# A change to a kernel

A Trainium2 kernel in raw Bass. Each change is traced through the code before it is run; then its result is given, and at the end why.

## The inputs

From the reference program:

~~~python
kernel_name = 'mk_flamingo_gated_d2_seqx_r8_696e46'
~~~

The reference program's inputs, by name, type and shape:

~~~text
x: float32 [4, 256, 256]
ctx_1024: float32 [4, 256, 128]
g_xattn: float32 [2]
g_ffn: float32 [2]
L0_xattn_Wq: float32 [128, 128]
L0_xattn_bq: float32 [128]
L0_xattn_Wk: float32 [128, 128]
L0_xattn_bk: float32 [128]
L0_ffn_w_gate_up: float32 [2048, 256]
L0_ffn_w_proj: float32 [256, 1024]
L1_xattn_in_proj_w: float32 [256, 128]
L1_xattn_conv_w: float32 [256, 4]
L1_xattn_conv_b: float32 [256]
L1_xattn_x_proj_w: float32 [40, 256]
L1_xattn_dt_proj_w: float32 [256, 8]
L1_xattn_dt_proj_b: float32 [256]
L1_xattn_A_log: float32 [256, 16]
L1_xattn_D: float32 [256]
L1_ffn_router_weight: float32 [256, 64]
L1_ffn_gate_proj: float32 [64, 256, 96]
L1_ffn_up_proj: float32 [64, 256, 96]
L1_ffn_down_proj: float32 [64, 96, 256]
~~~

## The kernel

This version passes the check below. Parts that the changes do not touch are left out, as marked.

~~~python
from contextlib import ExitStack
import numpy as np
import concourse.bass as bass
from concourse import mybir
ALU = mybir.AluOpType
ACT = mybir.ActivationFunctionType
AX = mybir.AxisListType
F32 = mybir.dt.float32
BF16 = mybir.dt.bfloat16
F16 = mybir.dt.float16
F32R = mybir.dt.float32r
I16 = mybir.dt.int16
I32 = mybir.dt.int32
P = 128
B, L, D, C = 4, 256, 256, 128
TOK = B * L
NT = TOK // P
# ... lines 18 to 22 left out
E, I, TOPK, CAP = 64, 96, 8, 128
HI, LO = 16, 8
assert CAP == P == HI * LO
GE = 8
GROUPS = ((0, 2), (2, E // GE))
FIRST = GROUPS[0][1] * GE
AT_ONCE = 1
RING = 16
PRE = 16
NX = 8
ROUNDS = E // NX
TAKEN = -3.0e38
LN_EPS = 1e-5
RMS_EPS = float(np.finfo(np.float32).eps)
# ... lines 37 to 42 stand in the diff
B_ROW = 32
PHASES = 4
STEPS = PHASES * DS
UNITS = STEPS // 4
ON_DVE = tuple(f for f in range(UNITS) if f % 4)
PAIRS = STEPS // 2
def part(ap, *dims, offset=0):
    return bass.AP(tensor=ap.tensor, offset=ap.offset + offset, ap=[list(ap.ap[0])] + [list(d) for d in dims])
def load_of_C(q):
    return q % (DS // 2) + (DS // 2) * (q // DS)
def silus_before(f):
    return sum(1 if g in ON_DVE else 2 for g in range(f))
class Semaphores:
    def __init__(self, sem):
# ... lines 57 to 81 left out
        self.cb_out = sem("cb_out")
# ... lines 83 to 110 left out
        self.m_ye = sem("m_ye")
# ... lines 112 to 156 left out
        self.ss_ps = sem("ss_ps")
        self.wpT_sb = sem("wpT_sb")
        self.y2_sb = sem("y2_sb")
        self.x3_ps = sem("x3_ps")
        self.x3_sb = sem("x3_sb")
        self.lg_ps = sem("lg_ps")
        self.pos_ps = sem("pos_ps")
        self.oh_ok = sem("oh_ok")
        self.tab_ps = sem("tab_ps")
        self.diag_ok = sem("diag_ok")
        self.idx_ps = sem("idx_ps")
        self.idx_step = sem("idx_step")
        self.m_xT_ps = sem("m_xT_ps")
# ... lines 170 to 175 stand in the diff
        self.coef_ok = sem("coef_ok")
        self.x2_sb = sem("x2_sb")
        self.r_top = sem("r_top")
        self.r_rep = sem("r_rep")
        self.r_slot = sem("r_slot")
        self.cb_sum = sem("cb_sum")
def build(nc, x, ctx_in, g_xattn, g_ffn, Wq, bq, Wk, bk, w_gate_up, w_proj, in_proj_w, conv_w, conv_b,
          x_proj_w, dt_proj_w, dt_proj_b, A_log, D_skip, router_w, gate_proj, up_proj, down_proj, out):
    with ExitStack() as stack:
        def sb(name, shape, dt=F32):
            return stack.enter_context(nc.sbuf_tensor(name, shape, dt))
        def sem(name):
            return stack.enter_context(nc.semaphore(name))
        bank = [stack.enter_context(nc.psum_tensor(f"bank{i}", [P, 512], F32)) for i in range(8)]
        bc_rows = nc.dram_tensor("bc_rows", [2 * DS, TOK], F32, kind="Internal").ap()
        routed = nc.dram_tensor("routed", [TOK, XW], F32, kind="Internal").ap()
        sums = nc.dram_tensor("sums", [NACC * AROWS, D], F32, kind="Internal").ap()
        x_res = sb("x_res", [P, NT, D])
# ... lines 194 to 204 left out
        tg = sb("tg", [P, 4])
# ... lines 206 to 228 left out
        wpT = sb("wpT", [P, HC, D])
# ... lines 230 to 236 left out
        ARENA = RING * (2 * 2 * I + D)
# ... lines 238 to 241 left out
        NQ = 16 * D + 2 * H
# ... lines 243 to 250 left out
        q_cols = (slice(0, 16 * D), slice(16 * D, NQ))
# ... lines 252 to 255 left out
        q_groups = (slice(0, 16 * D // GROUP), slice(16 * D // GROUP, NG))
# ... lines 257 to 268 left out
        ident = sb("ident", [P, P])
# ... lines 270 to 287 left out
        zero_f = sb("zero_f", [P, D])
# ... lines 289 to 291 left out
        d0, u0, s0 = delta[:, 0, 0:1], du[:, 0, 0:1], xs[:, 0, 0, :].bitcast(F32)
# ... lines 293 to 302 left out
        diag = part(s0, (GE * LO, GE), (GE, LO), (1, GE), offset=NT * E)
        rd = sb("rd", [P, GE, LO])
        lexp = part(s0, (1, GE * P // 2), offset=2 * NT * E).bitcast(F16).rearrange("p (g h l) -> p g h l", g=GE, h=HI)
        row1 = sb("row1", [P, E])
        fix = sb("fix", [P, E])
        row_i = sb("row_i", [P, E], I32)
        tok_i = sb("tok_i", [P, E], I32)
        xe = part(ssm_flat, (XW, NX), (1, XW))
        xeT = part(ssm_flat, (D, 2), (1, D), offset=2560)
        sg = part(ssm_flat, (P, 2), (1, I), offset=3072)
        hh = part(ssm_flat, (P, 2), (1, I), offset=3584)
        hhT = part(ssm_flat, (P, 2), (1, P), offset=4096)
        ye = part(ssm_flat, (D, NX), (1, D), offset=4608)
# ... lines 316 to 321 stand in the diff
        def of_gate():
            return bank[1][:, 0:I]
        def of_up():
            return bank[1][:, I:2 * I]
        def of_hidden():
            return bank[2][0:I, 0:P]
        def of_result():
            return bank[3][:, 0:D]
        def y_of(c, h):
            return bank[((0, 3), (6, 7))[c][h]][:, :]
        def x3_of(j):
            return bank[(5, 4, 0, 3)[j // 2]][:, (j % 2) * D:(j % 2) * D + D]
        tiles = "p a (b d) -> p (a b) d"
        acc_rows = [v.rearrange(tiles, d=D) for v in (delta[:, :, :], du[:, :, :], u[:, :, :], Bbc)]
        res = xnT[:, :, :].rearrange(tiles, d=D)
# ... lines 337 to 344 left out
        m_scatter = {k: sem(f"m_scatter{k}") for k in range(NX) if k not in ON_PE}
        ld_comb = [sem(f"ld_comb{k}") for k in range(4 * NACC)]
        block = stack.enter_context(nc.Block())
        halves = range(2)
        xn = [xw[:, j, 0:D] for j in range(NT)]
        def of_step(k):
            phase, n = k // DS, k % DS
            th, h = phase // 2, phase % 2
            return th, h, n, slice(th * 512, th * 512 + 512)
        @block.sync
        def _(sp):
            sp.dma_start(ctx_sb[:, :, :], ctx_in.rearrange("b (h p) c -> p (b h) c", p=P)).then_inc(s.ld_ctx, 16)
            sp.dma_start(w_small[:, :, :], in_proj_w.rearrange("(h p) d -> p h d", p=P)).then_inc(s.ld_inproj, 16)
            sp.dma_start(x_res[:, :, :], x.rearrange("b (h p) d -> p (b h) d", p=P)).then_inc(s.ld_x, 16)
            sp.dma_start(wq_sb[:, 0, :], Wq).then_inc(s.ld_wqk, 16)
            sp.dma_start(wq_sb[:, 1, :], Wk).then_inc(s.ld_wqk, 16)
            sp.dma_start(q_raw[:, 0:16 * D].rearrange("p (c d) -> p c d", d=D),
                         w_gate_up.rearrange("(c p) d -> p c d", p=P)).then_inc(s.ld_quant, 16)
            sp.dma_start(q_raw[:, 16 * D:NQ].rearrange("p (c d) -> p c d", d=H),
# ... lines 364 to 366 left out
            sp.dma_start(sums.rearrange("(p r) d -> p r d", p=P),
                         part(zero_f[:, :], (0, NACC * AROWS // P), (1, D))).then_inc(s.zfill, 16)
# ... lines 369 to 413 left out
            for c in range(2):
                t = slice(4 * c, 4 * c + 4)
                rows = routed.rearrange("(p j) n -> p j n", p=P)[:, t]
                sp.wait_ge(s.xn_sb, 2 * NT + 4 * c + 4)
                sp.dma_start(rows[:, :, 0:D], xw[:, t, 0:D]).then_inc(s.ld_routed, 16)
                sp.wait_ge(s.r_w, 2 * c + 2)
                sp.dma_start(rows[:, :, D:XW], xw[:, t, D:XW]).then_inc(s.ld_routed, 16)
            for k in range(2):
                sp.wait_ge(ld_moe[k], 48 * PRE // 4)
            sp.sem_inc(s.moe_ready, PRE // 2 - 1)
            with sp.Fori(PRE // 4, E // 4) as i:
                for b in range(2):
                    sp.wait_ge(s.m_y_ps, i * 4 + (2 * b + 2 - RING))
                    moe_load(b, i * 4 + 2 * b)
                    if b == 0:
                        sp.wait_ge(ld_moe[1], i * 48)
                    else:
                        sp.wait_ge(ld_moe[0], i * 48 + 48)
                    sp.sem_inc(s.moe_ready, 1)
            sp.wait_ge(ld_moe[1], 48 * (E // 4))
            sp.sem_inc(s.moe_ready, 1)
            def sum_load(a, t, done):
# ... lines 436 to 444 stand in the diff
                sp.wait_ge(s.cb_out, q + 1)
                sp.dma_start(out[q].rearrange("(h p) d -> p h d", p=P), res[:, 2 * q:2 * q + 2, :]).then_inc(s.st_out, 16)
            sp.wait_ge(s.st_out, 16 * B)
            sp.wait_ge(s.st_bc, 32)
            sp.wait_ge(s.zfill, 16)
        @block.gpsimd
        def _(pool):
            pool.memset(ident[:, :], 0.0).then_inc(s.c_fix, 1)
            pool.memset(ones_b[:, :], 1.0).then_inc(s.c_fix, 1)
            pool.memset(ones_f[:, :], 1.0).then_inc(s.c_fix, 1)
            pool.memset(mhalf[:, :], -0.5).then_inc(s.c_fix, 1)
            pool.memset(mean_f[:, :], 1.0 / D).then_inc(s.c_fix, 1)
            pool.wait_ge(s.c_fix, 5)
            pool.affine_select(out=ident[:, :], in_=ident[:, :], compare_op=ALU.not_equal, fill=1.0, base=0,
# ... lines 459 to 462 left out
            pool.tensor_copy(ident_b[:, :], ident[:, :]).then_inc(s.c_ident, 1)
# ... lines 464 to 468 left out
            others = [k for k in range(NX) if k not in ON_PE]
            for k in range(NX):
                plane = others.index(k) % NACC if k in others else 0
                pool.iota(part(sum_base[:, 0:1], (NX, ROUNDS), offset=k), [[0, ROUNDS]],
# ... lines 473 to 478 left out
            def ln_rstd(n, chunks=(0, 1)):
                for c in chunks:
                    t = slice(4 * c, 4 * c + 4)
                    pool.wait_ge(s.ln_stats, 16 * n - 8 + 8 * c)
                    pool.tensor_single_scalar(rstd[:, t], mv[:, t, 1], LN_EPS, op=ALU.add).then_inc(s.ln_v, 1)
# ... lines 484 to 490 left out
            def rest_of_du(h, t):
                pool.wait_ge(s.delta_sb, 2)
                pool.wait_ge(s.u_sb, 2)
                pool.tensor_tensor(du[:, h, t], delta[:, h, t], u[:, h, t], ALU.mult).then_inc(s.du_sb, 1)
            def rest_low(k):
                kc, c = k % 2, slice((k // 2) * 512, (k // 2) * 512 + 512)
# ... lines 497 to 500 left out
            def product(q):
# ... lines 502 to 507 left out
                pool.tensor_tensor(prod[:, a:b, :], hs[:, a:b, :], C_all[:, 2 * (q % 8):2 * (q % 8) + 2, :], ALU.mult).then_inc(s.prod_ok, 1)
            def pool_hidden(f):
# ... lines 510 to 513 left out
                pool.tensor_tensor(hT[f % 2], gate_sb, up_sb, ALU.mult).then_inc(s.h_ok, 1)
            def add_square(f):
                pool.wait_ge(s.hsq_ok, f + 1)
                pool.wait_ge(s.acc_ok, f + 2)
                pool.tensor_tensor(acc_sq[:, f // 8, :], acc_sq[:, f // 8, :], hsq[f % 2], ALU.add).then_inc(s.acc_ok, 1)
# ... lines 519 to 521 left out
            for f in range(UNITS - 1):
# ... lines 523 to 534 left out
                if f == 1:
                    rest_of_du(1, slice(0, TOK))
                if f == 2:
                    rest_of_du(0, slice(512, TOK))
# ... lines 539 to 543 left out
            def weights(c):
                t = slice(4 * c, 4 * c + 4)
                pool.wait_ge(s.r_mask, c + 1)
                pool.wait_ge(s.r_exp, 4 * c + 4)
                pool.tensor_tensor(xw[:, t, D:XW], prob[:, t, :], mask_b[:, t, :], ALU.mult).then_inc(s.r_w, 1)
            def share(c):
                t = slice(4 * c, 4 * c + 4)
                pool.wait_ge(s.r_w, 2 * c + 1)
                pool.wait_ge(s.r_topsum, 2 * c + 2)
                pool.tensor_tensor(xw[:, t, D:XW], xw[:, t, D:XW], part(rasum[:, 4 * c:4 * c + 1], (1, 4), (0, E)), ALU.mult).then_inc(s.r_w, 1)
            ln_rstd(4, (0,))
            weights(0)
            ln_rstd(4, (1,))
            share(0)
            weights(1)
            share(1)
            pool.iota(token, [[1, NT], [NT, P]], base=0, channel_multiplier=0,
                      allow_small_or_imprecise_dtypes=True).then_inc(s.m_oh, 1)
            pool.wait_ge(s.ld_routed, 64)
            def gather(e):
                k = e % NX
# ... lines 565 to 571 stand in the diff
                if scattered.index(e) >= NACC:
                    pool.wait_ge(m_scatter[before % NX], 16 * (before // NX + 1))
                pool.wait_ge(s.m_ye, e + 2)
                pool.indirect_dma_start(out=sums, out_offset=bass.IndirectOffsetOnAxis(ap=idx2[:, k, 1:2], axis=0),
                                        in_=ye[:, k, :], in_offset=None, compute_op=ALU.add).then_inc(m_scatter[k], 16)
            for e in range(NX):
# ... lines 578 to 590 stand in the diff
            act.dma_start(xp_sb, x_proj_w).then_inc(s.ld_ssmw, 16)
            act.dma_start(dtw_sb, dt_proj_w.rearrange("(h p) r -> p h r", p=P)).then_inc(s.ld_ssmw, 16)
            act.dma_start(conv_sb[:, :, :], conv_w.rearrange("(h p) k -> p h k", p=P)).then_inc(s.ld_cols, 16)
            act.dma_start(A_sb[:, :, :], A_log.rearrange("(h p) n -> p h n", p=P)).then_inc(s.ld_cols, 16)
            for k, v in enumerate((conv_b, dt_proj_b, D_skip)):
                act.dma_start(vec_rows[2 * k:2 * k + 2, :], v.rearrange("(h p) -> h p", p=P)).then_inc(s.ld_ssmw, 16)
            for k, v in enumerate((bq, bk)):
                act.dma_start(vec_rows[6 + k:7 + k, :], v.rearrange("(a p) -> a p", a=1)).then_inc(s.ld_ssmw, 16)
            for k, v in enumerate((g_xattn, g_ffn)):
                act.dma_start(gates[:, 2 * k:2 * k + 2], bass.AP(tensor=v.tensor, offset=v.offset, ap=[[0, P], [1, 2]])).then_inc(s.ld_cols, 16)
            NCOLS = 16 * 4
            act.wait_ge(s.c_pad, 1)
            for k in range(4):
                act.wait_ge(s.xin_ps, k + 1)
                act.activation(xin[:, k // 2, 2 * (k % 2):2 * (k % 2) + 2, DC - 1:], bank[(5, 6, 7, 0)[k]][:, :].rearrange("p (b l) -> p b l", l=L),
                               ACT.Copy).then_inc(s.xin_sb, 1)
            act.wait_ge(s.wT_ps, 2)
            act.wait_ge(s.c_pad, 2)
            for dst, n, src in ((0, DR, 0), (DR, DS, DR + DS)):
                act.activation(xprojT[:, :, dst:dst + n], part(bank[2][:, 0:1], (XD, 2), (1, n), offset=DI + src), ACT.Copy)
            act.activation(xprojT[:, :, B_ROW:B_ROW + DS], part(bank[2][:, 0:1], (XD, 2), (1, DS), offset=DI + DR), ACT.Copy).then_inc(s.wT_sb, 1)
            act.wait_ge(s.wT_ps, 3)
            act.activation(dtT[:, :], bank[3][0:DR, 0:DI], ACT.Copy).then_inc(s.wT_sb, 1)
            act.activation(cols[:, :], bank[3][:, DI:DI + 8], ACT.Copy).then_inc(s.wT_sb, 1)
            act.wait_ge(s.wT_ps, 4)
            act.activation(wqkT[:, :, :], part(bank[4][:, 0:1], (C, 2), (1, C)), ACT.Copy).then_inc(s.wT_sb, 1)
            act.wait_ge(s.ld_cols, NCOLS)
            act.activation(tg[:, :], gates[:, :], ACT.Tanh).then_inc(s.tg_sb, 1)
            act.activation(A_sb[:, :, :], A_sb[:, :, :], ACT.Exp).then_inc(s.Aneg, 1)
            act.wait_ge(s.Aneg, 1)
            act.activation(A_sb[:, :, :], A_sb[:, :, :], ACT.Copy, scale=-1.0).then_inc(s.Aneg, 1)
# ... lines 622 to 629 left out
            for k in range(4):
                act.wait_ge(s.xn1T_ps, k + 1)
                act.activation(xnT[:, k % 2, (k // 2) * 512:(k // 2) * 512 + 512], bank[(5, 6, 7, 0)[k]][:, :], ACT.Copy).then_inc(s.xn1T_sb, 1)
# ... lines 633 to 639 left out
            for c in range(2):
                for j in range(4 * c, 4 * c + 4):
                    act.wait_ge(s.att_r, 1)
                    act.activation(att[:, j, :], att[:, j, :], ACT.Copy, scale=rasum[:, j:j + 1]).then_inc(s.att_n, 1)
                act.wait_ge(s.xd_ps, c + 1)
                act.activation(xdbl[:, c * 512:(c + 1) * 512], bank[5 + c][0:XR, :], ACT.Copy).then_inc(s.xd_sb, 1)
# ... lines 646 to 648 left out
            for b in range(B):
                act.wait_ge(s.attT_ps, b + 1)
                act.activation(attT[:, 2 * b:2 * b + 2, :], bank[1 + b][:, :].rearrange("p (a m) -> p a m", m=L), ACT.Copy).then_inc(s.attT_sb, 1)
            def normalised_rows(c):
                act.wait_ge(s.nmr_ok, c + 1)
                for j in range(4 * c, 4 * c + 4):
                    act.activation(xn[j], x_res[:, j, :], ACT.Identity, bias=nmr[:, j:j + 1], scale=rstd[:, j:j + 1]).then_inc(s.xn_sb, 1)
# ... lines 656 to 669 left out
            for h in halves:
                act.activation(skip_diag[:, h, :], ident[:, :], ACT.Copy, scale=cols[:, 4 + h:5 + h]).then_inc(s.skip_ok, 1)
            normalised_rows(1)
            def keep_quantised(k):
# ... lines 674 to 676 left out
                act.activation(dst, src, ACT.Copy).then_inc(s.quantT_sb, 1)
            def keep_high(k):
                kc, c = k % 2, slice((k // 2) * 512, (k // 2) * 512 + 512)
                act.wait_ge(s.xn2T_ps, k + 1)
                act.wait_ge(s.q_step, 8)
                act.activation(xs[:, 0, kc, c], bank[1 + k][:, :], ACT.Copy).then_inc(s.xs_hi, 1)
            def keep_middle(k):
                kc, c = k % 2, slice((k // 2) * 512, (k // 2) * 512 + 512)
                act.wait_ge(s.xs_rest, k + 1)
                act.activation(xs[:, 1, kc, c], xnT[:, kc, c], ACT.Copy).then_inc(s.xs_mid, 1)
            def keep_du(p):
# ... lines 688 to 690 left out
                act.activation(bank[5][:, :], du[:, p % 2, (p // 2) * 512:(p // 2) * 512 + 512], ACT.Copy).then_inc(s.du_ps, 1)
            def keep_project_weights(k):
                act.wait_ge(s.quantT_ps, 5 + k)
                act.wait_ge(s.st_bc, 32)
                act.activation(wpT[:, :, k * P:k * P + P], bank[1 + k][:, :].bitcast(BF16).rearrange("p (a m) -> p a m", m=P), ACT.Copy).then_inc(s.wpT_sb, 1)
# ... lines 696 to 709 left out
            def keep_y(p):
                act.wait_ge(s.sum_ok, DS * (p + 1))
                act.activation(y_buf[:, p % 2, (p // 2) * 512:(p // 2) * 512 + 512], bank[3][:, :], ACT.Copy).then_inc(s.y_sb, 1)
            def keep_projection():
                for k in range(2):
                    act.wait_ge(s.proj_ok, 8)
                    act.activation(xw[:, 2 * k:2 * k + 2, 0:D], bank[1 + k][:, :].rearrange("p (a m) -> p a m", m=D), ACT.Copy).then_inc(s.po_copy, 1)
# ... lines 717 to 727 left out
            for f in range(UNITS):
# ... lines 729 to 738 left out
                if f not in ON_DVE:
                    act.activation(up_sb, bank[0][:, :], ACT.Copy).then_inc(s.silu_ok, 1)
# ... lines 741 to 754 left out
            def keep_x2(c):
                for kc in range(2):
                    act.wait_ge(s.xn4T_ps, 2 * c + kc + 1)
                    act.activation(x2T[:, kc, c * 512:c * 512 + 512], bank[6 + kc][:, :], ACT.Copy).then_inc(s.xn4T_sb, 1)
            def gate_z(c):
                act.wait_ge(s.nmr_ok, c + 3)
                for j in (4 * c, 4 * c + 2, 4 * c + 1, 4 * c + 3):
                    act.activation(xnT[:, j % 2, (j // 2) * L:(j // 2) * L + L], x_res[:, j, :], ACT.Silu,
# ... lines 763 to 777 left out
            for q, k in enumerate((5, 4, 0, 3)):
                act.activation(x_res[:, 2 * q:2 * q + 2, :], bank[k][:, :].rearrange("p (j d) -> p j d", d=D), ACT.Copy).then_inc(s.x3_sb, 1)
            act.sem_inc(s.m_hT, 1)
            act.sem_inc(s.m_ye, 1)
            act.sem_inc(s.m_xT, 1)
            def take_input(k, e):
                act.wait_ge(s.m_xT_ps, e + 1)
                act.activation(xeT[:, k % 2, :], of_input(), ACT.Copy).then_inc(s.m_xT, 1)
            def act_turned(k):
                act.activation(hhT[0:I, k % 2, :], of_hidden(), ACT.Copy).then_inc(s.m_hT, 1)
            def act_result(k, n):
                act.wait_ge(s.m_y_ps, n)
                act.wait_ge(s.idx_ok, n)
                act.activation(ye[:, k, :], of_result(), ACT.Copy).then_inc(s.m_ye, 1)
# ... lines 792 to 800 left out
                        act_turned(k)
                        act_result(k, k + 1)
                    if not (first and k < AT_ONCE + 2):
                        act_result((k - 2) % NX, e - 1)
                    if not (first and k < AT_ONCE + 1):
                        act.wait_ge(s.m_hT_ps, e + 1)
                        act_turned((k - 1) % NX)
            take_input(0, 0)
            act_experts(0, first=True)
            with act.Fori(1, ROUNDS - 1) as i:
                act_experts(i)
            act_experts(ROUNDS - 1, last=True)
            act_result(NX - 2, E - 1)
# ... lines 814 to 819 stand in the diff
            pe.wait_ge(s.ld_ctx, 16)
            for j in range(NT):
                ins = pe.transpose(bank[j // 4][:, (j % 4) * P:(j % 4) * P + P], ctx_sb[:, j, :], ident[:, :])
                if j % 4 == 3:
                    ins.then_inc(s.ctxT_ps, 1)
            pe.wait_ge(s.ld_inproj, 16)
            for h in halves:
                ins = pe.transpose(bank[5][:, h * P:h * P + P], w_small[:, h, :], ident[:, :])
            ins.then_inc(s.wT_ps, 1)
            pe.wait_ge(s.ctxT_sb, 3)
            for k in range(4):
                pe.matmul(bank[(5, 6, 7, 0)[k]][:, :], inprojT[:, (k // 2) * P:(k // 2) * P + P], ctxT[:, (k % 2) * 512:(k % 2) * 512 + 512],
                          start=True, stop=True).then_inc(s.xin_ps, 1)
            pe.wait_ge(s.ld_ssmw, 16 * 7)
            for h in halves:
                ins = pe.transpose(bank[2][:, DI + h * XD:DI + h * XD + XD], xp_sb[:, h * P:h * P + P], ident[0:XD, 0:XD])
            ins.then_inc(s.wT_ps, 1)
            for h in halves:
                pe.transpose(bank[3][0:DR, h * P:h * P + P], dtw_sb[:, h, :], ident[:, :])
            ins = pe.transpose(bank[3][:, DI:DI + 8], vec_rows, ident[0:8, 0:8])
            ins.then_inc(s.wT_ps, 1)
            pe.wait_ge(s.ld_wqk, 32)
            for h in halves:
                ins = pe.transpose(bank[4][:, h * P:h * P + P], wq_sb[:, h, :], ident[:, :])
            ins.then_inc(s.wT_ps, 1)
            def transpose_tokens(n, banks, done, halves=(0, 1)):
                for c in halves:
                    for kc in range(2):
                        for j in range(4):
                            pe.wait_ge(s.xn_sb, NT * (n - 1) + 4 * c + j + 1)
                            ins = pe.transpose(bank[banks[2 * c + kc]][:, j * P:j * P + P], xw[:, 4 * c + j, kc * P:kc * P + P], ident[:, :])
# ... lines 851 to 867 left out
            for b in range(B):
                for kh in halves:
                    for qh in halves:
                        pe.wait_ge(s.att_n, 2 * b + qh + 1)
                        ins = pe.transpose(bank[1 + b][:, kh * L + qh * P:kh * L + qh * P + P], att[:, 2 * b + qh, kh * P:kh * P + P], ident[:, :])
# ... lines 873 to 888 left out
            qv = q_r[:, q_cols[0]].rearrange("p (c d) -> p c d", d=D)
# ... lines 890 to 905 left out
            def sum_state(a, first=False):
                for t in range(4):
                    ins = pe.matmul(bank[3][:, t * P:t * P + P], prod[:, a, t * P:t * P + P], ident[:, :], start=first and t == 0, stop=False,
                                    is_transpose=True, skip_group_check=True)
# ... lines 910 to 916 left out
            def sum_late(f):
# ... lines 918 to 923 left out
                if f % 4 == 1:
                    p = f // 4
                    pe.wait_ge(s.skip_ok, 2)
                    for t in range(4):
                        a = (p // 2) * 512 + t * P
                        pe.matmul(bank[3][:, t * P:t * P + P], u[:, p % 2, a:a + P], skip_diag[:, p % 2, :], start=False, stop=False, skip_group_check=True)
            def project(f):
                pe.wait_ge(s.h_ok, f + 1)
                for t in range(4):
                    ins = pe.matmul(bank[1 + t // 2][:, (t % 2) * D:(t % 2) * D + D], hT[f % 2][:, t * P:t * P + P], wpT[:, f % 8, :],
                                    start=False, stop=False, skip_group_check=True)
                ins.then_inc(s.proj_ok, 1)
            def zero(banks):
                for k in banks:
                    pe.matmul(bank[k][:, :], zeros_b[:, 0:P], zeros_b[:, :], start=True, stop=False, skip_group_check=True)
# ... lines 939 to 989 left out
            def turn_x2(c):
# ... lines 991 to 993 left out
                for kc in range(2):
                    for j in range(4 * c, 4 * c + 4):
                        pe.wait_ge(s.x2_sb, j + 1)
                        ins = pe.transpose(bank[6 + kc][:, (j % 4) * P:(j % 4) * P + P], x_res[:, j, kc * P:kc * P + P], ident[:, :])
                    ins.then_inc(s.xn4T_ps, 1)
            def own_part(c):
                pe.wait_ge(s.xn4T_sb, 2 * c + 2)
                for j in range(4 * c, 4 * c + 4):
                    if j == 6:
                        pe.wait_ge(s.y_sb, 4)
                    for kc in range(2):
                        pe.matmul(x3_of(j)[:, kc * P:kc * P + P], x2T[:, kc, j * P:j * P + P], ident[:, :], start=j % 2 == 0 and kc == 0, stop=False,
                                  is_transpose=True, skip_group_check=True)
            def logits_of_x2(c):
                pe.wait_ge(s.x2_sb, 6 + 2 * c)
                pe.wait_ge(s.xn4T_sb, 2 * c + 2)
                for j in range(4 * c, 4 * c + 4):
                    for kc in range(2):
                        pe.matmul(bank[1 + c][:, (j % 4) * E:(j % 4) * E + E], x2T[:, kc, j * P:j * P + P], router_sb[:, kc, :],
                                  start=kc == 0 and j % 4 == 0, stop=False, skip_group_check=True)
            def logits_of_y(c):
                pe.wait_ge(s.y2_sb, 2 * c + 2)
                for j in range(4 * c, 4 * c + 4):
                    for h in halves:
                        ins = pe.matmul(bank[1 + c][:, (j % 4) * E:(j % 4) * E + E], u[:, h, j * P:j * P + P], router_sb[:, h, :],
                                        start=False, stop=h == 1, skip_group_check=True)
                ins.then_inc(s.lg_ps, 1)
            def add_y(c):
                for j in range(4 * c, 4 * c + 4):
                    for h in halves:
                        ins = pe.matmul(x3_of(j)[:, h * P:h * P + P], u[:, h, j * P:j * P + P], ident[:, :], start=False, stop=h == 1, is_transpose=True, skip_group_check=True)
# ... lines 1025 to 1031 left out
            def turn_y(c):
                pe.wait_ge(s.y_sb, 4)
                pe.wait_ge(s.xn4T_sb, 4 * c)
                for h in halves:
                    for t in range(4):
                        ins = pe.transpose(y_of(c, h)[:, t * P:t * P + P], y_buf[:, h, c * 512 + t * P:c * 512 + t * P + P], ident[:, :])
# ... lines 1038 to 1068 left out
            pe.wait_ge(s.idx_step, 1)
            pe.wait_ge(s.x3_sb, 4)
            pe.sem_inc(s.m_hT_ps, 1)
            def turn_input(k, landed):
                pe.wait_ge(m_gather[k], landed)
                for t in range(2):
                    ins = pe.transpose(of_input()[:, t * P:t * P + P], part(xe[:, k, 0:1], (2, P), offset=t), ident[:, :])
                ins.then_inc(s.m_xT_ps, 1)
            def turn_hidden(k, e):
                pe.wait_ge(s.m_hh, e + 2)
                pe.transpose(of_hidden(), hh[:, k % 2, :], ident[:, :]).then_inc(s.m_hT_ps, 1)
            def down(k, slot, e, first=False):
                pe.wait_ge(s.m_hT, e + 2)
# ... lines 1082 to 1100 stand in the diff
                        pe.wait_ge(s.moe_ready, i * (NX // 2) + (k // 2 + 1))
                    e = i * NX + k
                    slot = (i * NX) % RING + k
                    pe.wait_ge(s.m_xT, e + 2)
                    if not (first and k < 1):
                        pe.wait_ge(s.m_hh, e + 1)
                    for t in range(2):
                        ins = pe.matmul(bank[1][:, 0:2 * I], xeT[:, k % 2, t * P:t * P + P], w_gu[:, :, bass.ds(slot, 1), t * I:(t + 1) * I],
                                        start=t == 0, stop=t == 1)
                    ins.then_inc(s.m_gu_ps, 1)
                    if not (last and k == NX - 1):
                        turn_input((k + 1) % NX, i * 16 + (16 if k < NX - 1 else 32))
                    if first and k < AT_ONCE:
# ... lines 1114 to 1126 left out
                        pe.wait_ge(s.idx_step, 6)
                        zero((7,))
                    if not (first and k < 6):
                        place_of_step(k, i)
                    if first and k == 6:
                        by_slot(1)
            turn_input(0, 16)
            pe_experts(0, first=True)
            with pe.Fori(1, ROUNDS - 1) as i:
                pe_experts(i)
            pe_experts(ROUNDS - 1, last=True)
            down(NX - 2, RING - 2, E - 2)
            turn_hidden(NX - 1, E - 1)
# ... lines 1140 to 1150 stand in the diff
                for j in range(4 * c, 4 * c + 4):
                    dve.wait_ge(s.ln_r, 2 * n - 1 + j // 4)
                    dve.tensor_scalar(xn[j], x_res[:, j, :], mv[:, j, 0:1], rstd[:, j:j + 1], ALU.subtract, ALU.mult).then_inc(s.xn_sb, 1)
            def statistics(n, update=None, updated=None, chunks=(0, 1)):
                for c in chunks:
                    if update:
                        for j in range(4 * c, 4 * c + 4):
                            update(j)
                    for j in range(4 * c, 4 * c + 4):
                        if update:
                            dve.wait_ge(updated, j + 1)
                        dve.bn_stats(stats[:, j, :], x_res[:, j, :]).then_inc(s.ln_stats, 1)
                    for j in range(4 * c, 4 * c + 4):
                        dve.wait_ge(s.ln_stats, 16 * (n - 1) + 4 * c + j + 1)
                        dve.bn_aggr(mv[:, j, :], stats[:, j, :]).then_inc(s.ln_stats, 1)
            def mean_over_deviation(n, c):
                t = slice(4 * c, 4 * c + 4)
                dve.wait_ge(s.ln_r, 2 * n - 1 + c)
                dve.scalar_tensor_tensor(out=nmr[:, t], in0=mv[:, t, 0], scalar=-1.0, in1=rstd[:, t], op0=ALU.mult, op1=ALU.mult).then_inc(s.nmr_ok, 1)
# ... lines 1170 to 1180 left out
            def convolve(h):
                dve.wait_ge(s.xin_sb, 2 * h + 2)
                ub = u[:, h, :].rearrange("p (b l) -> p b l", l=L)
                for k in range(DC):
                    src = xin[:, h, :, k:k + L]
                    if k == 0:
                        dve.tensor_scalar(ub, src, conv_sb[:, h, 0:1], cols[:, h:h + 1], ALU.mult, ALU.add).then_inc(s.conv, 1)
                    else:
                        dve.wait_ge(s.conv, 4 * h + k)
                        dve.scalar_tensor_tensor(out=ub, in0=src, scalar=conv_sb[:, h, k:k + 1], in1=ub, op0=ALU.mult, op1=ALU.add).then_inc(s.conv, 1)
            def scales(part2):
                g = q_groups[part2]
                dve.wait_ge(s.q_cast, part2 + 1)
                dve.tensor_reduce(q_sum[:, g], qg[:, g, :], AX.X, ALU.add).then_inc(s.q_scales, 1)
                dve.wait_ge(s.q_scales, 2 * part2 + 1)
                dve.tensor_scalar(q_scale[:, g, :], part(q_sum[:, g.start:g.start + 1], (1, g.stop - g.start), (0, 2)), 1.0 / GROUP, 1e-8, ALU.mult, ALU.max).then_inc(s.q_scales, 1)
# ... lines 1197 to 1202 left out
            def restored(part2):
                t = q_cols[part2]
                dve.wait_ge(s.q_step, 2 * part2 + 2)
                dve.tensor_tensor(q_v[:, t], q_v[:, t], q_abs[:, t], ALU.add).then_inc(s.q_step, 1)
            def quantised(part2):
# ... lines 1208 to 1210 left out
                dve.tensor_tensor(q_sign[:, t], q_sign[:, t], q_m[:, t], ALU.mult).then_inc(s.q_step, 1)
                dve.wait_ge(s.q_step, 2 * part2 + 7)
                dve.tensor_tensor(q_r[:, t], q_v[:, t], q_sign[:, t], ALU.mult).then_inc(s.q_step, 1)
# ... lines 1214 to 1227 left out
            def softplus_rest(h, meanwhile):
                dve.wait_ge(s.sp_exp, h + 1)
                dve.tensor_scalar(Bbc[:, h, :], delta[:, h, :], 1.0, None, ALU.add).then_inc(s.sp_c, 1)
                dve.wait_ge(s.sp_c, 3 * h + 1)
                dve.scalar_tensor_tensor(out=Bbc[:, h, :], in0=Bbc[:, h, :], scalar=-1.0, in1=delta[:, h, :], op0=ALU.add, op1=ALU.subtract).then_inc(s.sp_c, 1)
# ... lines 1233 to 1237 left out
            def x1(j):
                dve.wait_ge(s.xm_ps, 2 * (j // 2) + 2)
                dve.scalar_tensor_tensor(out=x_res[:, j, :], in0=bank[1 + j // 2][:, (j % 2) * L:(j % 2) * L + L], scalar=tg[:, 0:1],
                                         in1=x_res[:, j, :], op0=ALU.mult, op1=ALU.add).then_inc(s.x1_sb, 1)
# ... lines 1242 to 1245 left out
            for h in halves:
                dve.wait_ge(s.sp_c, 3 * h + 3)
                dve.wait_ge(s.sp_ln, h + 1)
                dve.tensor_tensor(delta[:, h, :], Cbc[:, h, :], Bbc[:, h, :], ALU.add).then_inc(s.delta_sb, 1)
# ... lines 1250 to 1252 left out
            for k in range(4):
                kc, c = k % 2, slice((k // 2) * 512, (k // 2) * 512 + 512)
# ... lines 1255 to 1259 left out
            dve.tensor_tensor(bank[5][:, :], delta[:, 0, 0:512], u[:, 0, 0:512], ALU.mult).then_inc(s.du_ps, 1)
            dve.wait_ge(s.quantT_sb, 2)
            def mean_squares(c, src):
                dve.wait_ge(s.ss_ps, c + 1)
                dve.tensor_scalar(ssum[:, 4 * c:4 * c + 4], src[:, 0:4], 1.0 / H, RMS_EPS, ALU.mult, ALU.add).then_inc(s.ss_sb, 1)
            def state(k):
# ... lines 1266 to 1272 left out
                dve.tensor_tensor(x[:, :], bank[5][:, :], B_buf[q % 3][:, k % 2, :], ALU.mult).then_inc(s.dBu_ok, 1)
# ... lines 1274 to 1277 left out
                dve.tensor_tensor_scan(hs[:, k % 4, :], dA[:, k % 3, :], x[:, :], 0.0, ALU.mult, ALU.add).then_inc(s.scan_ok, 1)
            def hidden(f):
# ... lines 1280 to 1283 left out
                dve.tensor_tensor(hT[f % 2], gate_sb, bank[0][:, :], ALU.mult).then_inc(s.h_ok, 1)
# ... lines 1285 to 1297 left out
            def coefficient(c, n):
# ... lines 1299 to 1303 left out
                dve.tensor_scalar(coef[:, 4 * c:4 * c + 4], rinv[:, 4 * c:4 * c + 4], tg[:, 2:3], None, ALU.mult).then_inc(s.coef_ok, 1)
                dve.wait_ge(s.coef_ok, n)
            def x2(c):
                for j in range(4 * c, 4 * c + 4):
                    dve.scalar_tensor_tensor(out=x_res[:, j, :], in0=xn[j] if c == 0 else bank[1 + j // 2 - 2][:, (j % 2) * D:(j % 2) * D + D], scalar=coef[:, j:j + 1], in1=x_res[:, j, :], op0=ALU.mult, op1=ALU.add).then_inc(s.x2_sb, 1)
# ... lines 1309 to 1315 left out
            def x2_of(j):
                return x_res[:, j, :]
# ... lines 1318 to 1320 left out
            dve.tensor_tensor(prod[:, 2:4, :], hs[:, 2:4, :], C_all[:, DS - 2:DS, :], ALU.mult).then_inc(s.last_ok, 1)
# ... lines 1322 to 1329 left out
            dve.tensor_reduce(d_e[:, :], ident[:, :].rearrange("p (a b) -> p b a", b=GE), AX.X, ALU.add).then_inc(s.diag_ok, 1)
            dve.tensor_reduce(d_hi[:, :], ident[:, :].rearrange("p (a b) -> p a b", b=GE), AX.X, ALU.add).then_inc(s.diag_ok, 1)
            dve.wait_ge(s.diag_ok, 2)
            dve.tensor_copy(d_eh[:, :], d_e[:, :]).then_inc(s.diag_ok, 1)
            def gated(c, h):
                dve.wait_ge(s.y_turned, 2 * c + h + 1)
                dve.wait_ge(s.z_sb, 4 * c + 2 * h + 2)
                c2 = slice(c * 512, c * 512 + 512)
                dve.scalar_tensor_tensor(out=u[:, h, c2], in0=y_of(c, h), scalar=tg[:, 1:2], in1=xnT[:, h, c2], op0=ALU.mult, op1=ALU.mult).then_inc(s.y2_sb, 1)
# ... lines 1339 to 1343 left out
            def select(c):
                t = slice(4 * c, 4 * c + 4)
# ... lines 1346 to 1354 left out
                dve.tensor_scalar(pos[:, t, :], rep[:, t, :], 0.5 * TAKEN, 4096.0, ALU.is_ge, ALU.mult).then_inc(s.r_slot, 1)
            def shifts(c):
                t = slice(4 * c, 4 * c + 4)
                mean_over_deviation(4, c)
                dve.scalar_tensor_tensor(out=nmax[:, t], in0=top8[:, t, 0], scalar=-1.0, in1=rstd[:, t], op0=ALU.mult, op1=ALU.mult).then_inc(s.r_sub, 1)
            def top_sum(c):
                t = slice(4 * c, 4 * c + 4)
                dve.wait_ge(s.r_w, 2 * c + 1)
                dve.tensor_reduce(asum[:, t], xw[:, t, D:XW], AX.X, ALU.add).then_inc(s.r_topsum, 1)
# ... lines 1364 to 1372 left out
            dve.tensor_tensor(pos[:, :, :], pos[:, :, :], bank[7][:, :].rearrange("p (j e) -> p j e", e=E), ALU.add).then_inc(s.r_slot, 1)
            dve.wait_ge(s.r_slot, 3)
            dve.tensor_scalar(hi_i, pos_row, 0.125, -3.5 * 0.125, ALU.mult, ALU.add).then_inc(s.r_slot, 1)
# ... lines 1376 to 1378 left out
            dve.scalar_tensor_tensor(out=lo_h, in0=hi_i, scalar=-8.0, in1=pos_row, op0=ALU.mult, op1=ALU.add).then_inc(s.r_slot, 1)
            def match_first():
# ... lines 1381 to 1389 left out
                dve.tensor_tensor(v, v, part(row_of[:, 0, 0:1], (0, LO), (E, NT), (1, FIRST)), ALU.mult).then_inc(s.oh_ok, 1)
# ... lines 1391 to 1395 left out
            def match_lo():
# ... lines 1397 to 1401 left out
                dve.tensor_tensor(v, v, part(row_of[:, 0, 0:1], (0, LO), (E, NT), (1, (g1 - g0) * GE)), ALU.mult).then_inc(s.oh_ok, 1)
            def diagonals(a, steps=(0, 1, 2)):
                g0, g1 = GROUPS[a]
                n, g = g1 - g0, slice(g0, g1)
                if 0 in steps:
                    dve.wait_ge(s.tab_ps, a + 1)
                    dve.tensor_tensor(diag[:, g], bank[6 + a][:, g0 * GE * LO:g1 * GE * LO].rearrange("p (g l e) -> p g l e", g=n, l=LO),
                                      part(d_e[:, 0:1], (0, n), (0, LO), (1, GE)), ALU.mult).then_inc(s.diag_ok, 1)
                if 1 in steps:
                    dve.wait_ge(s.diag_ok, 4 + 3 * a)
                    dve.tensor_reduce(rd[:, g, :], diag[:, g], AX.X, ALU.add).then_inc(s.diag_ok, 1)
                if 2 in steps:
                    dve.wait_ge(s.diag_ok, 5 + 3 * a)
                    dve.tensor_tensor(lexp[:, g], part(rd[:, g0, 0:1], (LO, n), (0, HI), (1, LO)),
                                      part(d_hi[:, 0:1], (0, n), (1, HI), (0, LO)), ALU.mult).then_inc(s.diag_ok, 1)
            def rows(a):
                t = slice(GROUPS[a][0] * GE, GROUPS[a][1] * GE)
                dve.wait_ge(s.idx_ps, a + 1)
                if a == 0:
                    dve.tensor_scalar(idx2[:, :, 0], bank[6][:, 0:NX], -1.0, 0.0, ALU.add, ALU.max).then_inc(s.m_idx, NX)
                dve.tensor_copy(row1[:, t], bank[6 + a][:, t]).then_inc(s.idx_step, 1)
                dve.wait_ge(s.idx_step, 5 * a + 1)
                dve.tensor_scalar(tok_i[:, t], row1[:, t], -1.0, 0.0, ALU.add, ALU.max).then_inc(s.idx_step, 1)
                dve.tensor_scalar(fix[:, t], row1[:, t], 0.0, spare_row[:, 0:1], ALU.is_equal, ALU.mult).then_inc(s.idx_step, 1)
                dve.wait_ge(s.idx_step, 5 * a + 3)
                dve.scalar_tensor_tensor(out=fix[:, t], in0=row1[:, t], scalar=-1.0, in1=fix[:, t], op0=ALU.add, op1=ALU.add).then_inc(s.idx_step, 1)
                dve.wait_ge(s.idx_step, 5 * a + 4)
                dve.tensor_tensor(row_i[:, t], fix[:, t], sum_base[:, t], ALU.add).then_inc(s.idx_step, 1)
# ... lines 1430 to 1440 left out
            def places_of(b, e):
                dve.tensor_scalar(places[:, b, :, :].rearrange("p j m -> p (j m)"), token, part(fix[:, 0:1], (1, 1), offset=e), None,
                                  ALU.is_equal).then_inc(s.m_oh, 1)
            def two_parts(b, k, count):
                y, hi, lo = ye[:, k, :], ye_parts[:, b, 0, :], ye_parts[:, b, 1, :]
                dve.tensor_copy(hi, y).then_inc(s.m_oh, 1)
                dve.wait_ge(s.m_oh, count + 2)
                dve.tensor_tensor(lo, y, hi, ALU.subtract).then_inc(s.m_oh, 1)
            def dve_experts(i, first=False, last=False):
                for k in range(NX):
# ... lines 1451 to 1454 left out
                    dve.scalar_tensor_tensor(out=hh[:, k % 2, :], in0=sg[:, k % 2, :], scalar=part(xe[:, k, 0:1], (1, 1), offset=D + e),
                                             in1=of_up(), op0=ALU.mult, op1=ALU.mult).then_inc(s.m_hh, 1)
                    if k not in ON_PE and not first:
                        dve.wait_ge(m_scatter[k], i * 16)
# ... lines 1459 to 1463 left out
                    if k % 2 == 1 and not (first and k < 5):
                        if first:
                            dve.wait_ge(s.m_oh, 1)
                        else:
                            dve.wait_ge(s.m_placed, i * 8 + (k - 7))
                        b = ((k - 5) // 2) % 2
                        places_of(b, e - PLACED_LATE)
                        dve.wait_ge(s.m_ye, e - 2)
                        two_parts(b, (k - PLACED_LATE) % NX, i * 12 + (3 * k - 15) // 2 + 1)
                    if not last:
                        dve.wait_ge(s.m_hh, i * NX + (k + 2))
                        dve.tensor_copy(idx2[:, k, 0:1], tok_i[:, bass.ds(i * NX + (k + NX), 1)]).then_inc(s.m_idx, 1)
            dve_experts(0, first=True)
# ... lines 1477 to 1500 stand in the diff
        "L1_ffn_down_proj"]
def kernel(**inputs):
    import concourse.bacc as bacc
    from concourse.bass_utils import run_bass_kernel_spmd
    nc = bacc.Bacc("TRN2", target_bir_lowering=False, num_devices=1)
    arrays, args = {}, []
    for name in _INS:
        a = np.ascontiguousarray(inputs[name])
        arrays[f"in_{name}"] = a
        args.append(nc.dram_tensor(f"in_{name}", a.shape, mybir.dt.from_np(a.dtype), kind="ExternalInput").ap())
    args.append(nc.dram_tensor("out_x", (B, L, D), F32, kind="ExternalOutput").ap())
    build(nc, *args)
    r = run_bass_kernel_spmd(nc, [arrays], core_ids=[0])
    return r.results[0]["out_x"]
~~~

## The check

Each version is built for the chip and then run in the instruction-level simulator with its race detector on. The run must end, and the outputs must be finite and agree with the reference within bounds. A version can fail by a data race, a semaphore race, a deadlock, NaN or inf, wrong values, a read of memory that it has not written, or a refusal by the build. The simulator fills memory that was never written with NaN and refuses most reads of bytes that still belong to an earlier tile.

## Change 1, to the kernel above

~~~diff
--- before.py
+++ after.py
@@ -37,6 +37,8 @@
 NACC = 2
 ON_PE = (1, 3, 5, 7)
 PLACED_LATE = 4
+PLACED_TOO = E - 2
+SETS = E // 2 + 1
 AROWS = TOK + P
 XW = D + E
 XR = 48
@@ -170,6 +172,8 @@
         self.m_hh = sem("m_hh")
         self.m_oh = sem("m_oh")
         self.m_placed = sem("m_placed")
+        self.acc_sb = sem("acc_sb")
+        self.acc_turned = sem("acc_turned")
         self.m_xT = sem("m_xT")
         self.q_step = sem("q_step")
         self.xs_mid = sem("xs_mid")
@@ -316,6 +320,7 @@
         idx2 = sb("idx2", [P, NX, 2], I32)
         token = part(xin[:, 0, 0, 0:1], (1, TOK // 2)).bitcast(F16)
         places = nc.alloc_sbuf_tensor_at("places", [P, 2, NT, P], F32R, offset=at_wgu).ap()
+        acc_T = part(s0, (1024, 2), (512, 2), (1, 512))
         ye_parts = nc.alloc_sbuf_tensor_at("ye_parts", [P, 2, 2, D], F32R, offset=at_ffn).ap()
         def of_input():
             return bank[0][:, 0:D]
@@ -436,9 +441,9 @@
                 src = sums[a * AROWS:a * AROWS + TOK, :].rearrange("(p j) d -> p j d", j=NT)
                 sp.dma_start(acc_rows[a][:, t], src[:, t]).then_inc(done, 16)
             others = [k for k in range(NX) if k not in ON_PE]
-            for a in range(NACC):
+            for a in (1, 0):
                 for k in others[a::NACC]:
-                    sp.wait_ge(m_scatter[k], 16 * ROUNDS)
+                    sp.wait_ge(m_scatter[k], 16 * (ROUNDS if k != PLACED_TOO % NX else ROUNDS - 1))
                 for q in range(4):
                     sum_load(a, slice(2 * q, 2 * q + 2), ld_comb[4 * a + q])
             for q in range(4):
@@ -565,7 +570,7 @@
                 pool.wait_ge(s.m_idx, e + 1)
                 pool.indirect_dma_start(out=xe[:, k, :], out_offset=None, in_=routed,
                                         in_offset=bass.IndirectOffsetOnAxis(ap=idx2[:, k, 0:1], axis=0)).then_inc(m_gather[k], 16)
-            scattered = [e for e in range(E) if e % NX not in ON_PE]
+            scattered = [e for e in range(E) if e % NX not in ON_PE and e != PLACED_TOO]
             def scatter(e):
                 k = e % NX
                 before = scattered[scattered.index(e) - NACC]
@@ -578,13 +583,13 @@
                 gather(e)
             pool.wait_ge(s.zfill, 16)
             for e in range(E):
-                if e % NX not in ON_PE:
+                if e in scattered:
                     scatter(e)
                 if e + NX < E:
                     gather(e + NX)
             for k in range(NX):
                 if k not in ON_PE:
-                    pool.wait_ge(m_scatter[k], 16 * ROUNDS)
+                    pool.wait_ge(m_scatter[k], 16 * (ROUNDS if k != PLACED_TOO % NX else ROUNDS - 1))
                 pool.wait_ge(m_gather[k], 16 * ROUNDS)
         @block.scalar
         def _(act):
@@ -814,6 +819,10 @@
             act.wait_ge(s.m_hT_ps, E + 1)
             act_turned(NX - 1)
             act_result(NX - 1, E)
+            for t in range(2):
+                act.wait_ge(s.m_placed, E - 1 + t)
+                for h in range(2):
+                    act.activation(acc_T[:, h, t, :], bank[4 + 2 * h + t][:, :], ACT.Copy).then_inc(s.acc_sb, 1)
         @block.tensor
         def _(pe):
             pe.wait_ge(s.c_ident, 1)
@@ -1082,19 +1091,18 @@
                 if not first:
                     pe.wait_ge(s.m_ye, e + 1)
                 pe.matmul(of_result(), hhT[0:I, k % 2, :], w_dn[:, bass.ds(slot, 1), :], start=True, stop=True).then_inc(s.m_y_ps, 1)
-            def place(b, tiles):
-                for j in tiles:
+            def place(b, channels=(0, 1), tokens=(0, 1)):
+                for h in channels:
                     for c in range(2):
-                        ins = pe.matmul(bank[4 + j // 2][:, (j % 2) * D:(j % 2) * D + D], places[:, b, j, :], ye_parts[:, b, c, :],
-                                        start=False, stop=False, skip_group_check=True)
+                        for t in tokens:
+                            ins = pe.matmul(bank[4 + 2 * h + t][:, :], ye_parts[:, b, c, h * P:h * P + P], places[:, b, 4 * t:4 * t + 4, :],
+                                            start=False, stop=False, skip_group_check=True)
                 ins.then_inc(s.m_placed, 1)
             def place_of_step(k, i):
                 b = (k // 2 + 1) % 2
                 if k % 2 == 0:
                     pe.wait_ge(s.m_oh, i * 12 + (3 * k // 2 - 5))
-                    place(b, range(4))
-                else:
-                    place(b, range(4, 8))
+                place(b, (k % 2,))
             def pe_experts(i, first=False, last=False):
                 for k in range(NX):
                     if k % 2 == 0:
@@ -1140,11 +1148,21 @@
             down(NX - 1, RING - 1, E - 1)
             for k in range(2):
                 place_of_step(k, ROUNDS)
-            pe.wait_ge(s.m_oh, 1 + 3 * E // 2 - 3)
-            place(0, range(8))
-            pe.wait_ge(s.m_oh, 1 + 3 * E // 2)
+            pe.wait_ge(s.m_oh, 1 + 3 * (SETS - 2))
+            place(0)
+            pe.wait_ge(s.m_oh, 1 + 3 * (SETS - 1))
+            place(1)
+            pe.wait_ge(s.m_oh, 1 + 3 * SETS)
+            for t in range(2):
+                place(0, tokens=(t,))
+            pe.wait_ge(s.m_ye, E + 1)
             for q in range(4):
-                place(1, (2 * q, 2 * q + 1))
+                t = q // 2
+                pe.wait_ge(s.acc_sb, 2 * t + 2)
+                for j in (2 * q, 2 * q + 1):
+                    for h in range(2):
+                        ins = pe.transpose(bank[q][:, (j % 2) * D + h * P:(j % 2) * D + h * P + P], acc_T[:, h, t, (j % 4) * P:(j % 4) * P + P], ident[:, :])
+                ins.then_inc(s.acc_turned, 1)
         @block.vector
         def _(dve):
             def normalise(n, c):
@@ -1477,24 +1495,31 @@
             with dve.Fori(1, ROUNDS - 1) as i:
                 dve_experts(i)
             dve_experts(ROUNDS - 1, last=True)
-            dve.wait_ge(s.m_placed, E - 6)
-            places_of(0, E - 3)
-            dve.wait_ge(s.m_ye, E - 1)
-            two_parts(0, NX - 3, 1 + 3 * (E // 2 - 2))
-            dve.wait_ge(s.m_placed, E - 4)
-            places_of(1, E - 1)
-            dve.wait_ge(s.m_ye, E + 1)
-            two_parts(1, NX - 1, 1 + 3 * (E // 2 - 1))
+            def late_set(n, b, e, placed):
+                dve.wait_ge(s.m_placed, placed)
+                places_of(b, e)
+                dve.wait_ge(s.m_ye, e + 2)
+                two_parts(b, e % NX, 1 + 3 * n)
+            def add_plane(a, quarters):
+                for q in quarters:
+                    t = slice(2 * q, 2 * q + 2)
+                    dve.wait_ge(ld_comb[4 * a + q], 16)
+                    if a == 0:
+                        dve.wait_ge(s.cb_sum, q + 1)
+                    dve.scalar_tensor_tensor(out=res[:, t], in0=acc_rows[a][:, t], scalar=tg[:, 3:4], in1=(res if a == 0 else x_res)[:, t],
+                                             op0=ALU.mult, op1=ALU.add).then_inc(s.cb_sum, 1)
+            late_set(SETS - 3, 0, E - 3, E - 6)
+            add_plane(1, (0, 1))
+            late_set(SETS - 2, 1, E - 2, E - 4)
+            add_plane(1, (2, 3))
+            late_set(SETS - 1, 0, E - 1, E - 3)
+            add_plane(0, range(4))
             for q in range(4):
                 t = slice(2 * q, 2 * q + 2)
-                dve.wait_ge(s.m_placed, E - 2 + q)
-                dve.scalar_tensor_tensor(out=res[:, t], in0=bank[4 + q][:, :].rearrange("p (j d) -> p j d", d=D), scalar=tg[:, 3:4], in1=x_res[:, t], op0=ALU.mult, op1=ALU.add).then_inc(s.cb_sum, 1)
-            for a in range(NACC):
-                for q in range(4):
-                    t = slice(2 * q, 2 * q + 2)
-                    dve.wait_ge(ld_comb[4 * a + q], 16)
-                    dve.wait_ge(s.cb_sum, 4 * a + q + 1)
-                    dve.scalar_tensor_tensor(out=res[:, t], in0=acc_rows[a][:, t], scalar=tg[:, 3:4], in1=res[:, t], op0=ALU.mult, op1=ALU.add).then_inc(s.cb_sum if a < NACC - 1 else s.cb_out, 1)
+                dve.wait_ge(s.acc_turned, q + 1)
+                dve.wait_ge(s.cb_sum, 5 + q)
+                dve.scalar_tensor_tensor(out=res[:, t], in0=bank[q][:, :].rearrange("p (j d) -> p j d", d=D), scalar=tg[:, 3:4], in1=res[:, t],
+                                         op0=ALU.mult, op1=ALU.add).then_inc(s.cb_out, 1)
 _INS = ["x", "ctx_1024", "g_xattn", "g_ffn", "L0_xattn_Wq", "L0_xattn_bq", "L0_xattn_Wk", "L0_xattn_bk", "L0_ffn_w_gate_up",
         "L0_ffn_w_proj", "L1_xattn_in_proj_w", "L1_xattn_conv_w", "L1_xattn_conv_b", "L1_xattn_x_proj_w", "L1_xattn_dt_proj_w",
         "L1_xattn_dt_proj_b", "L1_xattn_A_log", "L1_xattn_D", "L1_ffn_router_weight", "L1_ffn_gate_proj", "L1_ffn_up_proj",
~~~

### Trace

1. Hunks in order.
 - Constants: `PLACED_TOO` = 62, `SETS` = 33.
 - New semaphores `acc_sb`, `acc_turned`.
 - `acc_T`: a view over `s0` (buffer `xs`), F32 [P, 2, 2, 512].
 - SP: planes are loaded in order (1, 0); slot 6 waits for 7×16.
 - Pool: `scattered` drops expert 62; the final waits follow.
 - ACT tail: four copies of banks 4 to 7 into `acc_T`.
 - PE: `place` swaps operands, so banks hold channels × tokens; the tail has one more set, then transposes into banks 0 to 3.
 - DVE tail: three late sets interleaved with `add_plane`, then a final add out of banks 0 to 3.

2. Operands of `place`. Stationary is `ye_parts[:, b, c, h * P:h * P + P]`, [128 slots, 128 channels]; moving is `places[:, b, 4 * t:4 * t + 4, :]`, [128 slots, 4, 128], which is 512 columns; both are F32R. The Trainium skill's TensorE page gives `lhsT.T @ rhs`, so the output is [128 channels, 512 tokens], one full 2 KiB bank. A 2-D output with a multi-dimensional moving operand already stands in `pe.matmul(bank[1][:, 0:2 * I], ..., w_gu[:, :, bass.ds(slot, 1), ...])`. Bank is 4+2h+t: h=0 takes 4 and 5, h=1 takes 6 and 7. The old tiles 0-3 took 4, 5 and tiles 4-7 took 6, 7, so each step writes the same two banks as before, and the `zero((7,))` in round 0 still precedes the k=7 step. Legal.

3. Count of `m_oh`. The Pool iota gives 1; each set adds 3 (places, hi, lo). In the rounds DVE makes experts 1, 3, ..., 59: sets 0 to 29, ending at 91. The tail makes n=30 (61), n=31 (62), n=32 (63), ending at 94, 97, 100. `two_parts(..., 1 + 3 * n)` waits for 3n+3, which is 1+3n plus places plus hi. PE waits are 1+3·31=94, 97, 100. All meet.

4. Count of `m_placed`. Round 0 has k=6, 7: 2. Rounds 1-7 add 56, giving 58. `place_of_step(0/1, ROUNDS)` gives 60, with its wait 96-5=91. `place(0)` gives 61, `place(1)` 62, the two token halves 63 and 64. ACT waits `E - 1 + t` = 63, 64. Exact.

5. Could DVE overwrite a set still being read? Set 30 (b=0) follows set 28, finished at 58 = E-6. Set 31 (b=1) follows set 29, finished at 60 = E-4. Set 32 (b=0) follows set 30, finished at 61 = E-3. The three arguments of `late_set` are these values.

6. `ye` reads: ACT starts `m_ye` with one `sem_inc`, so expert e is ready at e+2: 63, 64, 65, and `late_set` waits `e + 2`. Slots 5, 6, 7 get no later writer. The write of expert 62 into slot 6 must follow scatter 54; DVE waits `m_scatter[6]` ≥ 7·16 in round 7, and exactly seven scatters exist there (6, 14, ..., 54). No wait for an eighth remains: SP and Pool both use `ROUNDS - 1` for k=6.

7. Scatter chain. For e=60 `before` is 56, with a wait on `m_scatter[0]` of 128, met. Planes: k=0, 4 go to plane 0; k=2, 6 to plane 1. SP for a=1 waits k=2 at 128 (last is 58) and k=6 at 112, so plane 1 is complete before its load. Scatter 60 may still run, but it adds into plane 0 rows. Earlier the mirror case existed: plane 0 loading while 62 scattered to plane 1. The rows differ through `sum_base`, so these are disjoint bytes.

8. Does loading plane 1 earlier hit live data? Its target is `du`, now written after scatter 58. Printed live MoE buffers such as `idx2`, `fix`, `tok_i`, `row_i` (own tensors), `xe`, `hh`, `ye` (in `ssm_flat`) and `token` (in `xin`) are named apart from `du`. The `u0` views of the omitted lines serve the routing stage, which PE finishes in round 0. `res` (over `xnT`) is also written earlier; its printed readers, such as `gated`, are long finished. Aliases on omitted lines cannot be checked.

9. `acc_T` extent: 2·1024 = 2048 F32 words. `xs` has at least [2, 2, 1024] elements of at least 2 bytes (`xs[:, 0, kc, c]` and `xs[:, 1, kc, c]`), so at least 8192 bytes: it fits. `diag` and `lexp` live in it too, but their readers precede the expert rounds in DVE and PE order, and ACT writes only after `m_placed` 63, which depends on DVE's last `m_oh`. Every word read by a transpose is written first: `acc_sb` 2 for t=0, 4 for t=1.

10. PSUM collisions at the tail. ACT reads 4 and 6 after 63 while PE writes 5 and 7: different banks. It reads 5 and 7 after 64, when PE writes banks 0 to 3. Bank 0 was read by `take_input`, covered by the wait on `m_xT`; bank 1 by the `m_hh` wait in `turn_hidden`; bank 2 by `m_hT` in `down`; bank 3 by the new `pe.wait_ge(s.m_ye, E + 1)`. DVE reads bank q only after `acc_turned` q+1, when PE has moved to q+1.

11. Transposes: for j, t=q//2=j//4, columns (j%4)·128, output at (j%2)·256 + h·128. This restores [token p, tile j, channel]. Each transpose starts anew and clears only bits, not data (PSUM page), so the four in one bank all survive.

12. DVE sums. `add_plane(1)` starts from `x_res` and brings `cb_sum` to 1..4; `add_plane(0)` waits q+1 and gives 5..8; the last add waits 5+q and gives `cb_out` 1..4, as SP expects. All increments come from DVE in its own order, so no wait has two possible sources. Each contribution enters once: two planes, the placed banks, the residual.

13. Cycle? `add_plane(1, (0, 1))` holds DVE until scatter 58, which needs `m_ye` 60 and no tail set. PE meanwhile can finish `place(0)`. Plane 0 needs `m_ye` 62 for expert 60. ACT's results precede its `m_placed` waits. The chain ends.

14. Weighing: no fault is found. The riskiest access is ACT's drain of banks 4 and 6 while PE still accumulates, closed by `act.wait_ge(s.m_placed, E - 1 + t)` with `place(0, tokens=(t,))`. Remaining doubt is unseen aliases of `du`, `xnT` and `xs`. The forecast is a pass.

Verdict before the run: it passes the check (chance of passing: 84 in 100).

### Result

The version passed the check. It also gave the right result on a Trainium2 chip.

## Why change 1 passed

A near version deadlocked:

~~~text
DeadlockException: Deadlock detected!
simulate(): machine quiescent with 41 timeline(s) still parked — deadlock:
  core 0 I-1748: parked on SemWait { wait: SyncWait { sync_type: semaphore, id: 215, ant_name: Some("m_placed"), wait_mode: sem_ge_imm, wait_value: Some(65), wait_reg: None }, receive_overhead_ns: 8 }
  core 0 I-335: parked on SemWait { wait: SyncWait { sync_type: semaphore, id: 125, ant_name: Some("cb_out"), wait_mode: sem_ge_imm, wait_value: Some(1), wait_reg: None }, receive_overhead_ns: 0 }
[cut]
~~~

From that version to this one:

~~~diff
--- before.py
+++ after.py
@@ -821,5 +821,5 @@
             act_result(NX - 1, E)
             for t in range(2):
-                act.wait_ge(s.m_placed, E + 1 + t)
+                act.wait_ge(s.m_placed, E - 1 + t)
                 for h in range(2):
                     act.activation(acc_T[:, h, t, :], bank[4 + 2 * h + t][:, :], ACT.Copy).then_inc(s.acc_sb, 1)
@@ -1513,5 +1513,5 @@
             late_set(SETS - 2, 1, E - 2, E - 4)
             add_plane(1, (2, 3))
-            late_set(SETS - 1, 0, E - 1, E - 2)
+            late_set(SETS - 1, 0, E - 1, E - 3)
             add_plane(0, range(4))
             for q in range(4):
~~~

The easiest place to break is ACT's new drain, `act.wait_ge(s.m_placed, E - 1 + t)`: neither threshold may exceed PE's total, and they may not fall below one less than the total (t = 0) and the total itself (t = 1).

PE increments `m_placed` once per `place` call. Round 0 gives 2 (k = 6, 7), seven rounds of eight give 56, `place_of_step(k, ROUNDS)` gives 2, `place(0)` and `place(1)` one each, and the two calls `place(0, tokens=(t,))` one each: 64. So the waits are 63 and 64. At 63, banks 4 and 6 are final while PE may write only 5 and 7. This respects the rule on the Trainium skill's PSUM page that two engines must not touch one bank and quadrant at once.

The near version had `E + 1 + t`, so 65 and 66. Its message names a wait for `m_placed` at 65, one above everything PE issues. Without ACT's copies `acc_sb` stays at 0, so PE cannot pass `s.acc_sb, 2 * t + 2`, `acc_turned` stays at 0, DVE never increments `cb_out`, and SP parks on `cb_out` at 1, the second line printed. The total comes from the code; the unmet wait comes from the message.

The trace in hindsight. The forecast was right. Step 4 decided it: the recount of `m_placed` again gives 58, 60, 61, 62, 63, 64 against waits of 63 and 64. Step 13 followed the remaining chain far enough to exclude a cycle.

One clause of step 9 does not hold as written: it puts the readers of `diag` and `lexp` before the expert rounds, but PE calls `by_slot(1)` inside round 0 (`if first and k == 6:`), and its `pe.wait_ge(s.idx_step, 6)` there needs the first step of `rows(1)`. The step's conclusion stands, because ACT writes `acc_T` only after `m_placed` 63, long after round 0. 

Step 2 placed `zero((7,))` before the k = 7 step although the lines around it are left out. Steps 8 and 9 rested on left-out lines for aliases of `du`, `xnT` and `xs` and for their last readers. The simulator pass with its race detector settles these doubts for the simulator, and the separate chip run gave the right result.

To carry over. When a change splits or adds tail steps that increment a shared semaphore, recount every increment from the first round to the last, and check that each consumer's threshold neither exceeds the total nor falls before the step that finishes the banks it reads.
